# A change to a kernel

A Trainium2 kernel in raw Bass. Each change is traced through the code before it is run; then its result is given, and at the end why.

## The inputs

The reference program's inputs, by name, type and shape:

~~~text
L0_attn_a_x: float32 [2, 2048, 256]
L0_attn_a_Wq: float32 [256, 1024]
L0_attn_a_Wk: float32 [256, 1024]
L0_attn_a_Wv: float32 [256, 1024]
L0_attn_a_Wo: float32 [1024, 256]
L0_attn_a_bo: float32 [256]
L0_attn_b_W_q: float32 [256, 256]
L0_attn_b_W_k: float32 [256, 256]
L0_attn_b_W_v: float32 [256, 256]
L0_attn_b_W_o: float32 [256, 256]
L0_attn_b_log_c: float32 []
L0_attn_b_beta: float32 []
L0_attn_b_attention_bias: float32 []
L0_ffn_W_lin: float32 [256, 256]
L0_ffn_b_lin: float32 [256]
L0_ffn_gate_w: float32 [8, 256]
L0_ffn_left: float32 [8, 256, 4]
L0_ffn_right: float32 [8, 4, 256]
~~~

## The kernel

This version passes the check below. Parts that the changes do not touch are left out, as marked.

~~~python
from contextlib import ExitStack
import concourse.bass as bass
from concourse import mybir
F32 = mybir.dt.float32
F32R = mybir.dt.float32r
BF16 = mybir.dt.bfloat16
U32 = mybir.dt.uint32
ALU = mybir.AluOpType
ACT = mybir.ActivationFunctionType
AX = mybir.AxisListType
P = 128
BATCH, SEQ, D = 2, 2048, 256
TB = SEQ // P
NT = BATCH * TB
KC = D // P
LN_EPS = 1e-5
BANK = 512
class Env:
    pass
def make_env(nc, ctx):
    e = Env()
    e.ctx = ctx
    e.X = ctx.enter_context(nc.sbuf_tensor("X", [P, NT, D], F32))
# ... lines 24 to 30 left out
def stage_load(nc, env, x):
    with ExitStack() as ctx:
# ... lines 33 to 37 left out
        def _(sp):
            for q in range(4):
                sl = slice(q * NT // 4, (q + 1) * NT // 4)
                sp.dma_start(env.X[:, sl, :], xv[:, sl, :]).then_inc(x_loaded, 16)
            sp.wait_ge(x_loaded, 64)
# ... lines 43 to 52 left out
def stage_ln_stats(nc, env, name):
    with ExitStack() as ctx:
# ... lines 55 to 57 left out
        step = env.ctx.enter_context(nc.semaphore(f"{name}_step"))
        var_done = env.ctx.enter_context(nc.semaphore(f"{name}_var_done"))
        std_done = env.ctx.enter_context(nc.semaphore(f"{name}_std_done"))
        block = ctx.enter_context(nc.Block())
        @block.vector
        def _(dve):
            with dve.Fori(0, NT) as t:
                nc.vector.bn_stats(stats[:, bass.ds(t, 1), :].rearrange("p a s -> p (a s)"),
                                   env.X[:, bass.ds(t, 1), :].rearrange("p a d -> p (a d)")).then_inc(stats_done, 1)
            dve.wait_ge(stats_done, NT)
            m0, v0, m1, v1 = (stats[:, :, i] for i in (1, 2, 4, 5))
            nc.vector.tensor_tensor(tmp[:, 0, :], m0, m1, ALU.add).then_inc(step, 1)
            nc.vector.tensor_tensor(tmp[:, 1, :], m0, m1, ALU.subtract).then_inc(step, 1)
            nc.vector.tensor_tensor(tmp[:, 2, :], v0, v1, ALU.add).then_inc(step, 1)
            dve.wait_ge(step, 3)
            nc.vector.tensor_scalar(env.mean[:, :], tmp[:, 0, :], 0.5, None, ALU.mult).then_inc(step, 1)
            nc.vector.tensor_tensor(tmp[:, 3, :], tmp[:, 1, :], tmp[:, 1, :], ALU.mult).then_inc(step, 1)
            dve.wait_ge(step, 5)
            nc.vector.tensor_scalar(tmp[:, 3, :], tmp[:, 3, :], D / 4.0, None, ALU.mult).then_inc(step, 1)
            dve.wait_ge(step, 6)
            nc.vector.tensor_tensor(tmp[:, 0, :], tmp[:, 2, :], tmp[:, 3, :], ALU.add).then_inc(var_done, 1)
            dve.wait_ge(std_done, 1)
            nc.vector.reciprocal(env.rstd[:, :], tmp[:, 1, :]).then_inc(step, 1)
            dve.wait_ge(step, 7)
        @block.scalar
        def _(act):
            act.wait_ge(var_done, 1)
            nc.scalar.activation(tmp[:, 1, :], tmp[:, 0, :], ACT.Sqrt, bias=env.ln_eps[:, 0:1],
                                 scale=1.0 / D).then_inc(std_done, 1)
E, R = 8, 4
NB_OUT = D + E + E * R
def stage_ffn(nc, env, name, w_cat, right_aug, out=None):
    RA = E * R + 1
    with ExitStack() as ctx:
        def sb(n, shape, dt=F32):
            return ctx.enter_context(nc.sbuf_tensor(f"{name}_{n}", shape, dt))
        def sem(n):
            return env.ctx.enter_context(nc.semaphore(f"{name}_{n}"))
# ... lines 96 to 99 left out
        xnT = sb("xnT", [P, 2, D])
# ... lines 101 to 115 left out
        passed = sem("passed")
        block = ctx.enter_context(nc.Block())
        def ps_xT(j):
            return env.psum[:, j * BANK:j * BANK + D]
        def ps_joint(j, a, b):
            return env.psum[:, (2 + j) * BANK + a:(2 + j) * BANK + b]
        def ps_tlT(j):
            return env.psum[0:RA, (4 + j) * BANK:(4 + j) * BANK + P]
        def tile_of_X(t):
            return env.X[:, bass.ds(t, 1), :].rearrange("p a d -> p (a d)")
        @block.sync
        def _(sp):
            sp.dma_start(wc[:, :, :], w_cat.rearrange("(c p) n -> p c n", p=P)).then_inc(w_loaded, 16)
            sp.dma_start(ra[:, :], right_aug).then_inc(w_loaded, 16)
            if out is not None:
                ov = out.rearrange("(t p) d -> p t d", p=P)
                for q in range(8):
                    n = NT // 8
                    sp.wait_ge(x_added, (q + 1) * n)
                    sp.dma_start(ov[:, q * n:(q + 1) * n, :], env.X[:, q * n:(q + 1) * n, :]).then_inc(stored, 16)
                sp.wait_ge(stored, 16 * 8)
# ... lines 137 to 143 left out
        def _(dve):
            n_chain = [0]
            def link(ins, per_iter, i, k):
                ins.then_inc(chain, 1)
                dve.wait_ge(chain, i * per_iter + k)
                dve.sem_inc(passed, 1)
            def normalize(t, j, first=False):
                if not first:
# ... lines 152 to 157 left out
            def route(t, j):
                dve.wait_ge(joint_done, t + 1)
                nc.vector.reduce_max(nmax[:, j:j + 1], ps_joint(j, D, D + E), AX.X, negate=True).then_inc(max_done, 1)
# ... lines 161 to 171 left out
                nc.vector.tensor_tensor(tl[:, j, 0:E * R].rearrange("p (e r) -> p e r", r=R),
                                        ps_joint(j, D + E, NB_OUT).rearrange("p (e r) -> p e r", r=R),
                                        wgt[:, j, 2, :].unsqueeze(2).to_broadcast([P, E, R]),
                                        ALU.mult).then_inc(tl_done, 1)
            def add(t, j):
                dve.wait_ge(lora_done, t + 1)
                nc.vector.tensor_tensor(tile_of_X(t), ps_joint(j, 0, D), tile_of_X(t), ALU.add).then_inc(x_added, 1)
            for j in range(2):
                nc.vector.tensor_scalar(xn[:, j, :], env.X[:, j, :], env.mean[:, j:j + 1], env.rstd[:, j:j + 1],
                                        ALU.subtract, ALU.mult).then_inc(xn_done, 1)
            with dve.Fori(0, NT // 2 - 1) as pair:
# ... lines 183 to 188 left out
            for j in range(2):
                route(NT - 2 + j, j)
            for j in range(2):
                dve.wait_ge(lora_done, NT - 1 + j)
                nc.vector.tensor_tensor(env.X[:, NT - 2 + j, :], ps_joint(j, 0, D), env.X[:, NT - 2 + j, :],
                                        ALU.add).then_inc(x_added, 1)
            dve.wait_ge(x_added, NT)
        @block.scalar
        def _(act):
# ... lines 198 to 200 left out
            def exps(t, j):
                act.wait_ge(max_done, t + 1)
                nc.scalar.activation(prob[:, j, :], ps_joint(j, D, D + E), ACT.Exp, bias=nmax[:, j:j + 1],
# ... lines 204 to 207 left out
            nc.scalar.preload_act_table_set("exp_and_others")
            with act.Fori(0, NT // 2) as pair:
# ... lines 210 to 217 left out
        def _(pe):
# ... lines 219 to 232 left out
            def lora(t, j):
                pe.wait_ge(tl_done, t + 1)
                pe.sem_inc(passed, 1)
                nc.tensor.transpose(ps_tlT(j), tl[:, j, :], env.ident[:, :]).then_inc(tlT_done, 1)
                pe.wait_ge(tlT_copied, t + 1)
                nc.tensor.matmul(ps_joint(j, 0, D), tlT[:, j, :], ra[:, :], start=False, stop=True,
# ... lines 239 to 245 left out
            with pe.Fori(1, NT // 2) as pair:
# ... lines 247 to 256 left out
NIB = SEQ // IB
SCALE = DH ** -0.5
NEG = -1e30
def stage_attn_a(nc, env, wqk, wv, wo, bo, slopes):
    UNITS = 2 * TB
    chunks, evacs = [], []
    for u in range(UNITS):
        n = (u // 2 + 1) * P
        chunks.append([(a, min(a + 2 * BANK, n)) for a in range(0, n, 2 * BANK)])
# ... lines 266 to 274 left out
    def count(flags, upto):
        return sum(flags[:upto])
    n_dve = count(on_dve, NEV)
# ... lines 278 to 281 left out
    with ExitStack() as ctx:
        def sb(n, shape, dt=F32):
            return ctx.enter_context(nc.sbuf_tensor(f"a_{n}", shape, dt))
        def sem(n):
            return env.ctx.enter_context(nc.semaphore(f"a_{n}"))
        xn = sb("xn", [P, 4, D])
        xnT = sb("xnT", [P, KC, SEQ])
        wqk_sb = sb("wqk", [P, 2, 2, KC, 2, DH])
        wv_sb = sb("wv", [P, KC, 2 * DH])
        wo_sb = sb("wo", [P, D])
        bo_sb = sb("bo", [P, D])
        slope_sb = sb("slope", [P, HA])
        iota_j = sb("iota_j", [P, SEQ])
        bias = sb("bias", [P, 2, SEQ])
        mask = sb("mask", [P, P], BF16)
        q_st = sb("q_st", [P, 2, SEQ], F32R)
        k_hi = sb("k_hi", [P, 2, SEQ], F32R)
        k_lo = sb("k_lo", [P, 2, SEQ], F32R)
        v_sb = sb("v", [P, TB, 2 * DH])
        srow = sb("srow", [P, ROWS, SEQ])
# ... lines 302 to 314 left out
        scores_done, max_done, nmax_done = sem("scores_done"), sem("max_done"), sem("nmax_done")
        exp_done, zinv_done, zrep_done = sem("exp_done"), sem("zinv_done"), sem("zrep_done")
        probT_done, act_evac, dve_evac = sem("probT_done"), sem("act_evac"), sem("dve_evac")
        zT_done, zT_copied, av_done, oT_done = sem("zT_done"), sem("zT_copied"), sem("av_done"), sem("oT_done")
        op_done, x_added = sem("op_done"), sem("x_added")
        passed = sem("passed")
        block = ctx.enter_context(nc.Block())
        def bank(i, a=0, b=BANK):
            return env.psum[:, i * BANK + a:i * BANK + b]
        def ps_scores(c, width):
            return env.psum[:, (c % 2) * 2 * BANK:(c % 2) * 2 * BANK + width]
        def evacuate(eng, copy, u, g, dve_side):
            h, it = u % 2, u // 2
            il = it % 2
            for i, (a, z) in enumerate(evacs[u]):
# ... lines 330 to 332 left out
                eng.wait_ge(probT_done, g * NEV + e + 1)
                if it % 2 == 0 and i == 0 or (it % 2 == 0 and count(on_dve, e) == count(on_dve, evac0[u]) and dve_side):
                    if it >= 2:
                        eng.wait_ge(av_done, g * NIB + it // 2)
                    else:
                        eng.wait_ge(av_done, g * NIB)
# ... lines 339 to 341 left out
        def _(sp):
            sp.dma_start(bo_sb[:, :], bo.to_broadcast([P, D])).then_inc(consts, 16)
            sp.dma_start(slope_sb[:, :], slopes.to_broadcast([P, HA])).then_inc(consts, 16)
            with sp.Fori(0, BATCH) as b:
                with sp.Fori(0, PAIRS) as hp:
                    g = b * PAIRS + hp
                    sp.wait_ge(proj_done, g * NPROJ)
                    for h in range(2):
                        for c in range(2):
                            sp.dma_start(wqk_sb[:, h, :, :, c, :],
                                         wqk[bass.ds(hp * 2 + h, 1)].rearrange("a p t c d -> p (a t) c d")
                                         ).then_inc(w_loaded, 16)
                    sp.dma_start(wv_sb[:, :, :], wv[bass.ds(hp, 1)].rearrange("a p c d -> p (a c) d")).then_inc(w_loaded, 16)
                    sp.wait_ge(op_done, g * NIB)
                    sp.dma_start(wo_sb[:, :], wo[bass.ds(hp, 1)].rearrange("a p d -> p (a d)")).then_inc(wo_loaded, 16)
        @block.gpsimd
        def _(pool):
            pool.iota(iota_j[:, :], pattern=[[1, SEQ]], base=0, channel_multiplier=0,
# ... lines 360 to 365 left out
        def _(dve):
            dve.wait_ge(consts, 32)
            dve.wait_ge(iota_done, 1)
            with dve.Fori(0, BATCH) as b:
                with dve.Fori(0, TB // 4) as quad:
                    for j in range(4):
                        t = b * TB + quad * 4 + j
                        dve.wait_ge(xT_done, (b * TB + quad * 4) * 1)
                        xt = env.X[:, bass.ds(t, 1), :].rearrange("p a d -> p (a d)")
                        nc.vector.tensor_scalar(xn[:, j, :], xt, env.mean[:, bass.ds(t, 1)],
                                                env.rstd[:, bass.ds(t, 1)], ALU.subtract, ALU.mult).then_inc(xn_done, 1)
                    for j in range(4):
                        t = b * TB + quad * 4 + j
                        xt = env.X[:, bass.ds(t, 1), :].rearrange("p a d -> p (a d)")
                        dve.wait_ge(xn_done, t + 1)
                        nc.vector.tensor_tensor(xt, xt, bo_sb[:, :], ALU.add).then_inc(x_added, 1)
                with dve.Fori(0, PAIRS) as hp:
                    g = b * PAIRS + hp
                    added = b * TB + TB + g * NIB
                    for h in range(2):
                        dve.wait_ge(max_done, g * NCH)
                        nc.vector.tensor_scalar(bias[:, h, :], iota_j[:, :], slope_sb[:, bass.ds(hp * 2 + h, 1)],
                                                -1.0 / SCALE, ALU.mult, ALU.mult).then_inc(bias_done, 1)
                    for v in range(NQK):
                        blk, h, t = v // 4, v // 2 % 2, v % 2
                        cols = slice(blk * BANK, (blk + 1) * BANK)
# ... lines 392 to 400 left out
                    for s in range(STEPS):
                        u = s
                        if u < UNITS:
# ... lines 404 to 408 left out
                            for i, (a, z) in enumerate(chunks[u]):
                                dve.wait_ge(scores_done, g * NCH + chunk0[u] + i + 1)
                                dve.sem_inc(passed, 1)
                                nc.vector.tensor_tensor_reduce(
                                    out=srow[:, row, a:z], in0=ps_scores(chunk0[u] + i, z - a), in1=bias[:, h, a:z],
                                    scale=1.0, scalar=-3e38, op0=ALU.add, op1=ALU.max,
# ... lines 415 to 432 left out
                        for ib in range(NIB):
                            if av_step[ib] + 1 == s:
                                dve.wait_ge(av_done, g * NIB + ib + 1)
# ... lines 436 to 442 left out
                            if op_step[ib] + 1 == s:
                                dve.wait_ge(op_done, g * NIB + ib + 1)
                                dve.wait_ge(x_added, added + ib)
                                xt = env.X[:, bass.ds(b * TB + 2 * ib, 2), :].rearrange("p a d -> p (a d)")
# ... lines 447 to 451 left out
        def _(act):
            nc.scalar.preload_act_table_set("exp_and_others")
            with act.Fori(0, BATCH) as b:
                with act.Fori(0, TB // 4) as quad:
                    for c in range(KC):
                        k = (b * (TB // 4) + quad) * KC + c
                        act.wait_ge(xT_done, (b * TB + quad * 4 + 4))
                        nc.scalar.activation(xnT[:, c, bass.ds(quad * BANK, BANK)], bank(4 + c), ACT.Copy
                                             ).then_inc(xT_copied, 1)
                with act.Fori(0, PAIRS) as hp:
                    g = b * PAIRS + hp
                    act.wait_ge(av_done, g * NIB)
# ... lines 464 to 467 left out
                    act.wait_ge(scores_done, g * NCH)
                    for v in range(NQK):
                        blk, h, t = v // 4, v // 2 % 2, v % 2
                        cols = slice(blk * BANK, (blk + 1) * BANK)
# ... lines 472 to 474 left out
                    for s in range(STEPS):
                        if 0 <= s - 1 < UNITS:
# ... lines 477 to 479 left out
                            nc.scalar.activation(srow[:, u % ROWS, 0:n], srow[:, u % ROWS, 0:n], ACT.Exp,
                                                 bias=nmax[:, u:u + 1], scale=SCALE,
                                                 accum_out=zsum[:, u:u + 1]).then_inc(exp_done, 1)
                        for ib in range(NIB):
                            if av_step[ib] == s:
                                act.wait_ge(av_done, g * NIB + ib + 1)
                                act.wait_ge(oT_done, g * NIB + ib)
                                nc.scalar.activation(zT[:, :], bank(6 + ib % 2, IB, BANK), ACT.Copy).then_inc(zT_copied, 1)
# ... lines 488 to 490 left out
        def _(pe):
            pe.wait_ge(mask_done, 2)
            with pe.Fori(0, BATCH) as b:
                with pe.Fori(0, TB // 4) as quad:
# ... lines 495 to 502 left out
                pe.sem_inc(passed, 1)
                with pe.Fori(0, PAIRS) as hp:
# ... lines 505 to 514 left out
                    for v in range(NQK):
# ... lines 516 to 520 left out
                        for c in range(KC):
                            last = nc.tensor.matmul(bank((NV + v) % 4),
                                                    wqk_sb[:, h, t, c, :, :].rearrange("p a d -> p (a d)"),
                                                    xnT[:, c, blk * BANK:(blk + 1) * BANK],
# ... lines 525 to 527 left out
                    def scores(u):
                        it, h = u // 2, u % 2
                        rows = slice(it * P, (it + 1) * P)
                        for i, (a, z) in enumerate(chunks[u]):
# ... lines 532 to 534 left out
                            for s0 in range(a, z, BANK):
                                s1 = min(s0 + BANK, z)
                                o = ps_scores(c, 2 * BANK)[:, s0 - a:s1 - a]
# ... lines 538 to 544 left out
                            last.then_inc(scores_done, 1)
                    def transposes(u):
                        pe.wait_ge(exp_done, g * UNITS + u + 1)
                        for i, (a, z) in enumerate(evacs[u]):
                            e = evac0[u] + i
                            p = e - 2
                            if p >= 0:
                                if on_dve[p]:
                                    pe.wait_ge(dve_evac, g * n_dve + count(on_dve, p + 1))
                                else:
                                    pe.wait_ge(act_evac, g * n_act + p + 1 - count(on_dve, p + 1))
# ... lines 556 to 562 left out
                    def product_with_v(ib):
# ... lines 564 to 574 left out
                        pe.wait_ge(dve_evac, g * n_dve + count(on_dve, e))
                        pe.wait_ge(act_evac, g * n_act + e - count(on_dve, e))
# ... lines 577 to 582 left out
                        last.then_inc(av_done, 1)
# ... lines 584 to 602 left out
HB, DB = 16, 16
GUARD = 1e-5
FLOOR = 1e-12
AUG = DB + 2
SPLITS = 7
Q_PARTS, K_PARTS = "hmlhmhl", "hmlmhlh"
KST = SPLITS * AUG
# ... lines 610 to 628 stand in the diff
        w_in = y_ring[:, 3, 0:KC * 3 * D].rearrange("p (c n) -> p c n", c=KC)
        sq = a_ring[:, 0, 0:2 * 3 * D].rearrange("p (j n) -> p j n", j=2)
        osq = y_ring[:, 0:2, :].rearrange("p a n -> p (a n)")
        oT = y_ring[:, 2, 0:2 * D].rearrange("p (j n) -> p j n", j=2)
        wo_sb = y_ring[:, 3, 0:KC * D].rearrange("p (c n) -> p c n", c=KC)
        ra_rep = sb("ra_rep", [P, 2, SEQ])
        qT = sb("qT", [KST, 2, SEQ], BF16)
        kT = sb("kT", [KST, 2, SEQ], BF16)
        v_aug = sb("v_aug", [P, 2, TB, 32])
# ... lines 638 to 640 left out
        arr = sb("arr", [P, 4, TB * HB])
        o_sb = sb("o_sb", [P, BANK])
        zinv = sb("zinv", [P, TB])
        sc = sb("sc", [P, 24])
        NS_Q, E_K, EN_K, CAP_K = range(4)
        tmp = a_ring[:, 0, :].rearrange("p (i n) -> p i n", n=TB * HB)
        nsq = a_ring[:, 1, 0:3 * TB * HB].rearrange("p (i n) -> p i n", n=TB * HB)
        ons = a_ring[:, 2, 0:3 * TB * HB].rearrange("p (i n) -> p i n", n=TB * HB)
        raT = a_ring[:, 3, 0:2 * P].rearrange("p (c k) -> p c k", c=2)
# ... lines 650 to 656 stand in the diff
        block = ctx.enter_context(nc.Block())
        def bank(i, a=0, b=BANK):
            return env.psum[:, i * BANK + a:i * BANK + b]
        def half_ps(j):
            return env.psum[:, j * 2 * BANK:(j + 1) * 2 * BANK]
        (LOGC, BETA, C, SC, NEG_S, SHIFT, XMAX, ONE, MINUS1, C2, NEG_C) = range(11)
        def col(i, n=1):
# ... lines 664 to 679 stand in the diff
                sp.wait_ge(S["ra_stored"], (b + 1) * 16)
                def load_ra(h, j):
                    g = b * HB + h
                    if not (isinstance(h, int) and h < 2):
                        sp.wait_ge(S["scores_read"], (g - 1) * 2 * NCHK)
                    else:
                        sp.wait_ge(S["scores_read"], b * HB * 2 * NCHK)
                    src = ra_scratch[bass.ds(b, 1)].rearrange("a (t h) k -> (a h) t k", h=HB)[bass.ds(h, 1)]
                    sp.dma_start(ra_rep[:, j, :].rearrange("p (t k) -> p t k", k=P), src.to_broadcast([P, TB, P])
                                 ).then_inc(S[f"ra_loaded{j}"], 16)
                load_ra(0, 0)
                load_ra(1, 1)
                with sp.Fori(0, HB // 2 - 1) as i:
                    load_ra(i * 2 + 2, 0)
# ... lines 694 to 699 stand in the diff
            nc.gpsimd.memset(v_aug[:, :, :, :], 0.0).then_inc(S["zeroed"], 1)
# ... lines 701 to 713 stand in the diff
                def of(i):
                    return arr[:, i, :].rearrange("p (t h) -> p t h", h=HB)[:, :, bass.ds(h, 1)]
                def toks(i):
# ... lines 717 to 726 stand in the diff
                step(nc.gpsimd.memset(aug[:, 0, :, DB + 1:AUG], 1.0))
                step(nc.gpsimd.tensor_copy(aug[:, 1, :, 0:DB], toks(1)))
                step(nc.gpsimd.tensor_copy(aug[:, 1, :, DB:DB + 1], of(E_K)))
                step(nc.gpsimd.tensor_copy(aug[:, 1, :, DB + 1:AUG], of(EN_K)))
                sync()
                pool.wait_ge(S["grpT_done"], g * 4)
                pool.sem_inc(S["passed"], 1)
                a2 = aug[:, :, :, :].rearrange("p a t d -> p (a t) d")
                s2 = stack[:, :, :, :, :].rearrange("p a t s d -> p (a t) s d")
                for i in range(3):
                    step(nc.gpsimd.tensor_copy(s2[:, :, i, :], a2))
                    sync()
                    if i < 2:
                        step(nc.gpsimd.tensor_tensor(a2, a2, s2[:, :, i, :], ALU.subtract))
                        sync()
                for i, order in enumerate((Q_PARTS, K_PARTS)):
                    for n_s in range(3, SPLITS):
                        step(nc.gpsimd.tensor_copy(stack[:, i, :, n_s, :], stack[:, i, :, "hml".index(order[n_s]), :]))
# ... lines 745 to 758 stand in the diff
            def link(ins):
                n_chain[0] += 1
                ins.then_inc(S["chain"], 1)
                dve.wait_ge(S["chain"], n_chain[0])
            T = 11
            dve.sem_inc(S["sum_done"], A_RING)
            dve.wait_ge(S["scal_loaded"], 16)
            link(nc.vector.memset(col(ONE), 1.0))
            link(nc.vector.memset(col(MINUS1), -1.0))
# ... lines 768 to 787 left out
            link(nc.vector.tensor_scalar(col(NEG_S), col(T + 3), -1.0, None, ALU.mult))
            link(nc.vector.tensor_scalar(col(SHIFT), col(T + 3), MAX_DIST / 2, None, ALU.mult))
# ... lines 790 to 803 left out
            def t3(x):
                return x.rearrange("p t (h d) -> p t h d", d=DB)
            with dve.Fori(0, BATCH) as b:
                base[0], base[1] = b * FACTORS + n0, 0
                dve.wait_ge(S["x_added"], b * TB)
                for t in range(TB):
                    if t >= 4:
                        dve.wait_ge(S["xT_done"], b * TB + t - 3)
                    nc.vector.tensor_scalar(xn[:, t % 4, :], env.X[:, bass.ds(b * TB + t, 1), :].rearrange("p a d -> p (a d)"),
                                            env.mean[:, bass.ds(b * TB + t, 1)], env.rstd[:, bass.ds(b * TB + t, 1)],
                                            ALU.subtract, ALU.mult).then_inc(S["xn_done"], 1)
                nh = nsq.rearrange("p a (t h) -> p a t h", h=HB)
                for t in range(TB):
                    dve.wait_ge(S["sq_done"], b * TB + t + 1)
                    nc.vector.reduce_sum(nh[:, :, t, :], sq[:, t % 2, :].rearrange("p (a h d) -> p a h d", a=3, d=DB),
                                         AX.X).then_inc(S["nsq_done"], 1)
# ... lines 820 to 840 left out
                for i, f in enumerate((3, 4, 2)):
                    dst = tok[:, i, :, :].rearrange("p t n -> p (t n)").rearrange("p (n d) -> p n d", d=DB)
                    chained(nc.vector.tensor_tensor(dst, dst, tmp[:, f, :].unsqueeze(2).to_broadcast([P, TB * HB, DB]),
                                                    ALU.mult))
                dve.sem_inc(S["factors_done"], 1)
                def root_sum(g, k):
# ... lines 847 to 853 stand in the diff
                    dve.wait_ge(S["sum_done"], g * NCHK + k + 1)
                    for s in range(2):
                        dve.wait_ge(S["scores_done"], g * 2 * NCHK + 2 * k + s + 1)
                        nc.vector.scalar_tensor_tensor(out=a[:, s * HALF:(s + 1) * HALF],
                                                       in0=ra_rep[:, j, s * HALF:(s + 1) * HALF], scalar=cap[:, j, k:k + 1],
                                                       in1=half_ps(s), op0=ALU.min, op1=ALU.mult).then_inc(S["scores_read"], 1)
                def clamp(g, k):
                    a = a_ring[:, slot(A_RING, k), :]
                    dve.wait_ge(S["scores_read"], g * 2 * NCHK + 2 * k + 2)
                    nc.vector.tensor_scalar(a, a, 1.0, 1.0 + GUARD, ALU.add, ALU.max).then_inc(S["a_ready"], 1)
# ... lines 864 to 867 left out
                def out_copy(g):
                    dve.wait_ge(S["av_done"], av((g + 1) * NCHK))
                    dve.wait_ge(S["oT_done"], g)
                    nc.vector.tensor_copy(o_sb[:, :], out_bank(g_par)).then_inc(S["o_copied"], 1)
                def out_scale(g, h):
# ... lines 873 to 875 left out
                    nc.vector.reciprocal(z.unsqueeze(3), o[:, :, :, DB:DB + 1]).then_inc(S["arr_freed"], 1)
                    dve.wait_ge(S["arr_freed"], g + 1)
                    for i in range(4):
                        dst = t3(tok[:, 0, 4 * i:4 * i + 4, :])[:, :, bass.ds(h, 1), :].rearrange("p t a d -> p t (a d)")
                        last = nc.vector.tensor_tensor(dst, o[:, i, :, 0:DB],
                                                       z[:, i, :].unsqueeze(2).to_broadcast([P, 4, DB]), ALU.mult)
                        last.then_inc(S["o_done"], 1)
                def out_bank(par):
                    return bank(4 + par)
                for i in range(4):
                    group_copied(b * HB, i, 0)
                dve.wait_ge(S["grp_copied"], b * HB * 4 + 4)
                def head(h, j, first, last):
# ... lines 889 to 900 stand in the diff
                        if not first and k == 11:
                            out_scale(g - 1, h - 1)
# ... lines 903 to 908 stand in the diff
                    head(i * 2 + 2, 0, False, False)
                head(HB - 1, 1, False, True)
                g = b * HB + HB
                for k in range(NCHK - D_LAG, NCHK):
                    root_sum(g, k - NCHK)
                g_par = 1
                out_copy(g - 1)
                out_scale(g - 1, HB - 1)
                dve.wait_ge(S["o_done"], g * 4)
                o_all = tok[:, 0, :, :].rearrange("p t n -> p (t n)")
                dve.wait_ge(S["av_done"], av(g * NCHK))
                nc.vector.tensor_tensor(osq, o_all, o_all, ALU.mult).then_inc(S["osq_done"], 1)
                dve.wait_ge(S["osq_done"], b + 1)
                nc.vector.reduce_sum(ons[:, 0, :], osq.rearrange("p (n d) -> p n d", d=DB), AX.X).then_inc(S["osum_done"], 1)
                dve.wait_ge(S["oroot_done"], b + 1)
                chained(nc.vector.tensor_scalar(ons[:, 1, :], ons[:, 1, :], col(SC), 1e-30, ALU.mult, ALU.max))
                chained(nc.vector.reciprocal(ons[:, 0, :], ons[:, 1, :]))
                chained(nc.vector.tensor_scalar(ons[:, 1, :], ons[:, 0, :], col(XMAX), 1.0, ALU.mult, ALU.min))
                o3 = o_all.rearrange("p (n d) -> p n d", d=DB)
                nc.vector.tensor_tensor(o3, o3, ons[:, 1, :].unsqueeze(2).to_broadcast([P, TB * HB, DB]), ALU.mult
# ... lines 929 to 934 stand in the diff
                    chained(nc.vector.tensor_copy(col(T + 10), col(ONE)))
                assert base[1] == FACTORS, base[1]
                dve.wait_ge(S["x_added"], (b + 1) * TB)
        @block.scalar
        def _(act):
            act.wait_ge(S["gz_done"], 1)
            T = 11
            nc.scalar.activation(col(T + 2, 2), col(T, 2), ACT.Exp).then_inc(S["scal"], 1)
            act.wait_ge(S["scal"], 1)
            nc.scalar.activation(col(T + 4, 2), col(T + 2, 2), ACT.Ln, bias=col(ONE)).then_inc(S["scal"], 1)
            act.wait_ge(S["gz_done"], 2)
            nc.scalar.activation(col(SC), col(C), ACT.Sqrt).then_inc(S["scal"], 1)
            act.wait_ge(S["gz_done"], 3)
            nc.scalar.activation(col(T + 9), col(T + 7), ACT.Ln).then_inc(S["scal"], 1)
            with act.Fori(0, BATCH) as b:
                act.wait_ge(S["x_added"], b * TB)
                for q in range(TB // 4):
                    act.wait_ge(S["xT_done"], b * TB + 4 * q + 4)
                    for c in range(KC):
                        nc.scalar.activation(xnT[:, c, q * BANK:(q + 1) * BANK], bank(4 + c), ACT.Copy
                                             ).then_inc(S["xT_copied"], 1)
                for t in range(TB):
                    act.wait_ge(S["proj_done"], b * TB + t + 1)
                    ps = half_ps(t % 2)[:, 0:3 * D]
                    if t >= 2:
                        act.wait_ge(S["nsq_done"], b * TB + t - 1)
                    nc.scalar.activation(sq[:, t % 2, :], ps, ACT.Square).then_inc(S["sq_done"], 1)
                    nc.scalar.activation(tok[:, :, t, :], ps.rearrange("p (a n) -> p a n", a=3), ACT.Copy
                                         ).then_inc(S["tok_copied"], 1)
                act.wait_ge(S["nsq_done"], (b + 1) * TB)
                nc.scalar.activation(tmp[:, 0:3, :], nsq, ACT.Sqrt).then_inc(S["root_all"], 1)
                act.wait_ge(S["x_all"], b + 1)
                nc.scalar.activation(tmp[:, 3:5, :], tmp[:, 0:2, :], ACT.Tanh).then_inc(S["th_all"], 1)
# ... lines 968 to 1002 stand in the diff
                for t in range(TB):
                    act.wait_ge(S["loT_done"], b * TB + t + 1)
                    if t >= 2:
                        act.wait_ge(S["out_done"], b * TB + t - 1)
                    nc.scalar.activation(oT[:, t % 2, :], bank(t % 2, 0, D), ACT.Copy).then_inc(S["loT_copied"], 1)
        @block.tensor
        def _(pe):
            pe.sem_inc(S["av_done"], Y_RING)
            with pe.Fori(0, BATCH) as b:
# ... lines 1012 to 1021 left out
                for t in range(TB):
                    if t >= 2:
                        pe.wait_ge(S["tok_copied"], b * TB + t - 1)
                    for a, z in ((0, BANK), (BANK, 3 * D)):
# ... lines 1026 to 1044 left out
                def scores(g, k, j, first):
                    for s in range(2):
                        n = g * 2 * NCHK + 2 * k + s
                        if first and k == 0:
                            pe.wait_ge(S["scores_read"], g * 2 * NCHK)
                        elif k > 0:
                            pe.wait_ge(S["scores_read"], n - 1)
                        else:
                            pe.wait_ge(S["scores_read"], g * 2 * NCHK - (1 - s))
                        for i in range(2):
                            cs = slice(s * HALF + i * BANK, s * HALF + (i + 1) * BANK)
                            last = nc.tensor.matmul(half_ps(s)[:, i * BANK:(i + 1) * BANK], kT[:, j, k * P:(k + 1) * P],
                                                    qT[:, j, cs], start=True, stop=True)
                        last.then_inc(S["scores_done"], 1)
# ... lines 1059 to 1068 stand in the diff
                    return g_first[0] if g_first[0] is not None else g - 1
                g_first = [None]
                def out_transposes(g):
                    pe.wait_ge(S["o_copied"], g + 1)
                    for c in range(4):
                        last = nc.tensor.transpose(bank(6, c * P, (c + 1) * P), o_sb[:, c * P:(c + 1) * P], env.ident[:, :])
                    last.then_inc(S["oT_done"], 1)
                for i in range(4):
                    group(b * HB, i, 0)
                pe.wait_ge(S["grp_copied"], b * HB * 4 + 4)
                def head(h, j, first, last):
                    g = b * HB + h
                    for k in range(NCHK):
                        scores(g, k, j, first)
                        if k >= AV_LAG:
                            g_first[0] = b * HB if first else None
                            product(g, k - AV_LAG, j)
                            g_first[0] = None
                        elif not first:
                            product(g - 1, k + NCHK - AV_LAG, 1 - j)
                        if not first and k == 10:
                            out_transposes(g - 1)
                        if not last and 12 <= k < 16:
                            if k == 12:
                                pe.wait_ge(S["o_done"], g * 4)
                                pe.wait_ge(S["scores_read"], g * 2 * NCHK)
                            group(g + 1, k - 12, 1 - j)
                    if not last:
                        pe.wait_ge(S["grp_copied"], (g + 2) * 4)
                        pe.sem_inc(S["passed"], 1)
                head(0, 0, True, False)
                with pe.Fori(0, HB // 2 - 1) as i:
                    head(i * 2 + 1, 1, False, False)
                    head(i * 2 + 2, 0, False, False)
                head(HB - 1, 1, False, True)
                g = b * HB + HB
                for k in range(NCHK - AV_LAG, NCHK):
# ... lines 1106 to 1109 left out
                for t in range(TB):
# ... lines 1111 to 1117 left out
                    if t >= 2:
                        pe.wait_ge(S["x_added"], b * TB + t - 1)
                    for c in range(KC):
                        last = nc.tensor.matmul(bank(2 + t % 2, 0, D), oT[:, t % 2, c * P:(c + 1) * P], wo_sb[:, c, :],
                                                start=(c == 0), stop=(c == KC - 1))
                    last.then_inc(S["out_done"], 1)
# ... lines 1124 to 1129 stand in the diff
        stage_ln_stats(nc, env, "ln0")
        stage_attn_a(nc, env, wqk, wv, wo, bo, slopes)
# ... lines 1132 to 1138 stand in the diff
    import numpy as np
    import concourse.bacc as _bacc
    from concourse.bass_utils import run_bass_kernel_spmd as _run
    i = {k[3:]: np.asarray(v) for k, v in inputs.items()}
    wqk = np.stack([i[n].reshape(KC, P, HA, DH).transpose(2, 1, 0, 3) for n in ("attn_a_Wq", "attn_a_Wk")], 2)
    base = np.float32((2.0 ** 8) ** (1.0 / HA))
    slopes = (np.float32(1.0) / base ** np.arange(1, HA + 1, dtype=np.float32)).reshape(1, HA)
    arrays = {
        "x": i["attn_a_x"].reshape(BATCH * SEQ, D),
        "wqk": wqk,
        "wv": i["attn_a_Wv"].reshape(KC, P, PAIRS, 2 * DH).transpose(2, 1, 0, 3),
        "wo": i["attn_a_Wo"].reshape(PAIRS, 2 * DH, D),
        "bo": i["attn_a_bo"].reshape(1, D),
        "slopes": slopes,
        "w_cat": np.concatenate([i["ffn_W_lin"].T, i["ffn_gate_w"].T, i["ffn_left"].transpose(1, 0, 2).reshape(D, E * R)], 1),
        "right_aug": np.concatenate([i["ffn_right"].reshape(E * R, D), i["ffn_b_lin"].reshape(1, D)], 0),
        "w_qkv": np.concatenate([i["attn_b_W_q"].T, i["attn_b_W_k"].T, i["attn_b_W_v"].T], 1),
        "w_o": i["attn_b_W_o"].T,
# ... lines 1157 to 1160 left out
    for name, a in arrays.items():
        a = np.ascontiguousarray(a)
        fed[f"in_{name}_dram"] = a
        args[name] = nc.dram_tensor(f"in_{name}_dram", a.shape, F32, kind="ExternalInput").ap()
    args["out"] = nc.dram_tensor("out_0_dram", (BATCH * SEQ, D), F32, kind="ExternalOutput").ap()
    program(nc, **args)
    r = _run(nc, [fed], core_ids=[0])
    return r.results[0]["out_0_dram"].reshape(BATCH, SEQ, D)
~~~

## The check

Each version is built for the chip and then run in the instruction-level simulator with its race detector on. The run must end, and the outputs must be finite and agree with the reference within bounds. A version can fail by a data race, a semaphore race, a deadlock, NaN or inf, wrong values, a read of memory that it has not written, or a refusal by the build. The simulator fills memory that was never written with NaN and refuses most reads of bytes that still belong to an earlier tile.

## Change 1, to the kernel above

~~~diff
--- before.py
+++ after.py
@@ -610,19 +610,21 @@
 COLS = SEQ
 NCHK = TB
 HALF = COLS // 2
-A_RING, Y_RING = 4, 4
+A_RING, Y_RING = 4, 8
 BATCHED = 4
-AV_LAG = 6
+SQUARES = "PDAAPDDAPDAAPDDA"
+AV_LAG = Y_RING + 1
 D_LAG = 4
 MAX_DIST = 14.4
-def stage_attn_b(nc, env, w_qkv, w_o, scalars, ra_scratch):
+def stage_attn_b(nc, env, w_qkv, w_o, scalars, ra_scratch, x_scratch):
     with ExitStack() as ctx:
         def sb(n, shape, dt=F32):
             return ctx.enter_context(nc.sbuf_tensor(f"b_{n}", shape, dt))
         def sem(n):
             return env.ctx.enter_context(nc.semaphore(f"b_{n}"))
         tok = sb("tok", [P, 3, TB, D])
-        y_ring = sb("y_ring", [P, Y_RING, COLS])
+        y_ring = sb("y_ring", [P, Y_RING // 2, COLS])
+        x_ring = env.X[:, :, :].rearrange("p t d -> p (t d)").rearrange("p (s n) -> p s n", n=COLS)
         a_ring = sb("a_ring", [P, A_RING, COLS])
         xnT = y_ring[:, 0:KC, :]
         xn = y_ring[:, 2, :].rearrange("p (j d) -> p j d", d=D)[:, 0:4, :]
@@ -650,7 +652,7 @@
         names = ("scal_loaded scal chain w_loaded wo_loaded zeroed xn_done xT_done xT_copied proj_done tok_copied "
                  "sq_done nsq_done root_all x_all th_all ra_done raT_done raT_copied ra_stored ra_loaded0 ra_loaded1 factors_done "
                  "pool_step stack_done grpT_done grp_copied "
-                 "scores_done scores_read a_ready sq_chunk root_done sum_done ln_done w_done av_done "
+                 "x_saved x_back v_ready scores_done scores_read a_ready sq_A sq_D sq_P root_done sum_done ln_done w_done av_done "
                  "o_copied oT_done o_done osq_done osum_done oroot_done o_scaled loT_done loT_copied out_done "
                  "x_added gz_done arr_freed passed").split()
         S = {n: sem(n) for n in names}
@@ -664,16 +666,32 @@
             return sc[:, i:i + n]
         def slot(ring, k):
             return k % ring
+        def y_slot(k):
+            s = k % Y_RING
+            return y_ring[:, s, :] if s < Y_RING // 2 else x_ring[:, s - Y_RING // 2, :]
         def av(n):
             return n + Y_RING
         def summed(n):
             return n + A_RING
+        def squared(g, k):
+            return g * SQUARES.count(SQUARES[k]) + SQUARES[:k].count(SQUARES[k])
+        def square_by(eng, engine, name, g, k):
+            if SQUARES[k] != name:
+                return
+            eng.wait_ge(S["a_ready"], g * NCHK + k + 1)
+            eng.wait_ge(S["av_done"], g * NCHK + k + 1)
+            a = a_ring[:, slot(A_RING, k), :]
+            engine.tensor_tensor(y_slot(k), a, a, ALU.mult).then_inc(S["sq_" + name], 1)
         @block.sync
         def _(sp):
             sp.dma_start(sc[:, LOGC:BETA + 1], scalars.to_broadcast([P, 2])).then_inc(S["scal_loaded"], 16)
             with sp.Fori(0, BATCH) as b:
                 sp.wait_ge(S["x_added"], b * TB)
                 sp.dma_start(w_in, w_qkv.rearrange("(c p) n -> p c n", p=P)).then_inc(S["w_loaded"], 16)
+                xs = x_scratch.rearrange("(t p) d -> p t d", p=P)
+                for q in range(4):
+                    ts = slice(q * NT // 4, (q + 1) * NT // 4)
+                    sp.dma_start(xs[:, ts, :], env.X[:, ts, :]).then_inc(S["x_saved"], 16)
                 sp.wait_ge(S["raT_copied"], b + 1)
                 sp.dma_start(ra_scratch[bass.ds(b, 1)].rearrange("a (c p) k -> p (a c) k", p=P), raT
                              ).then_inc(S["ra_stored"], 16)
@@ -694,6 +712,12 @@
                     load_ra(i * 2 + 3, 1)
                 sp.wait_ge(S["av_done"], av((b + 1) * HB * NCHK))
                 sp.dma_start(wo_sb, w_o.rearrange("(c p) n -> p c n", p=P)).then_inc(S["wo_loaded"], 16)
+                sp.wait_ge(S["x_saved"], (b + 1) * 64)
+                for q in range(4):
+                    ts = slice(q * NT // 4, (q + 1) * NT // 4)
+                    sp.dma_start(env.X[:, ts, :], xs[:, ts, :]).then_inc(S["x_back"], 16)
+                sp.wait_ge(S["x_back"], (b + 1) * 64)
+                sp.sem_inc(S["passed"], 1)
         @block.gpsimd
         def _(pool):
             count = [0]
@@ -701,13 +725,17 @@
             pool.wait_ge(S["zeroed"], 1)
             nc.gpsimd.memset(v_aug[:, :, :, DB:DB + 1], 1.0).then_inc(S["zeroed"], 1)
             pool.wait_ge(S["zeroed"], 2)
-            PREP = 21
-            def prep(b, h, j):
+            PREP = 20
+            def prep(b, h, j, squares=False):
                 g = b * HB + h
+                todo = [k for k in range(NCHK) if SQUARES[k] == "P"] if squares else []
+                every = PREP // max(len(todo), 1)
                 n = [0]
                 def step(ins):
                     n[0] += 1
                     ins.then_inc(S["pool_step"], 1)
+                    if todo and n[0] % every == 0:
+                        square_by(pool, nc.gpsimd, "P", g - 1, todo.pop(0))
                 def sync():
                     pool.wait_ge(S["pool_step"], g * PREP + n[0])
                     pool.sem_inc(S["passed"], 1)
@@ -717,10 +745,8 @@
                     return tok[:, i, :, :].rearrange("p t (h d) -> p t h d", d=DB)[:, :, bass.ds(h, 1), :].rearrange(
                         "p t a d -> p t (a d)")
                 if not (isinstance(h, int) and h < 2):
-                    pool.wait_ge(S["av_done"], av((g - 1) * NCHK))
                     pool.wait_ge(S["scores_read"], (g - 1) * 2 * NCHK)
                     pool.sem_inc(S["passed"], 1)
-                step(nc.gpsimd.tensor_copy(v_aug[:, j, :, 0:DB], toks(2)))
                 step(nc.gpsimd.tensor_copy(cap[:, j, :].unsqueeze(2), of(CAP_K)))
                 step(nc.gpsimd.tensor_copy(aug[:, 0, :, 0:DB], toks(0)))
                 step(nc.gpsimd.tensor_copy(aug[:, 0, :, DB:DB + 1], of(NS_Q)))
@@ -745,14 +771,24 @@
                 sync()
                 assert n[0] == PREP, n[0]
                 pool.sem_inc(S["stack_done"], 1)
+                if not (isinstance(h, int) and h < 2):
+                    pool.wait_ge(S["av_done"], av((g - 1) * NCHK))
+                    pool.sem_inc(S["passed"], 1)
+                nc.gpsimd.tensor_copy(v_aug[:, j, :, 0:DB], toks(2)).then_inc(S["v_ready"], 1)
+                while todo:
+                    square_by(pool, nc.gpsimd, "P", g - 1, todo.pop(0))
             with pool.Fori(0, BATCH) as b:
                 pool.wait_ge(S["factors_done"], b + 1)
                 pool.sem_inc(S["passed"], 1)
                 prep(b, 0, 0)
-                prep(b, 1, 1)
+                pool.wait_ge(S["x_saved"], (b + 1) * 64)
+                pool.sem_inc(S["passed"], 1)
+                prep(b, 1, 1, squares=True)
                 with pool.Fori(0, HB // 2 - 1) as i:
-                    prep(b, i * 2 + 2, 0)
-                    prep(b, i * 2 + 3, 1)
+                    prep(b, i * 2 + 2, 0, squares=True)
+                    prep(b, i * 2 + 3, 1, squares=True)
+                for k in range(NCHK):
+                    square_by(pool, nc.gpsimd, "P", b * HB + HB - 1, k)
         @block.vector
         def _(dve):
             n_chain = [0]
@@ -847,7 +883,7 @@
                     n = g * NCHK + k
                     dve.wait_ge(S["root_done"], n + 1)
                     kk = k % NCHK
-                    y = y_ring[:, slot(Y_RING, kk), :]
+                    y = y_slot(kk)
                     nc.vector.tensor_tensor(y, a_ring[:, slot(A_RING, kk), :], y, ALU.add).then_inc(S["sum_done"], 1)
                 def argument(g, k, j):
                     a = a_ring[:, slot(A_RING, k), :]
@@ -889,12 +925,13 @@
                     nonlocal g_par
                     g = b * HB + h
                     dve.wait_ge(S[f"ra_loaded{j}"], (g - j) * 8 + 16)
-                    dve.wait_ge(S["pool_step"], g * 21 + 21)
+                    dve.wait_ge(S["pool_step"], g * 20 + 20)
                     for k in range(NCHK):
                         if k >= D_LAG or not first:
                             root_sum(g, k - D_LAG)
                         argument(g, k, j)
                         clamp(g, k)
+                        square_by(dve, nc.vector, "D", g, k)
                         if not first and k == 9:
                             g_par = 1 - j
                             out_copy(g - 1)
@@ -903,6 +940,7 @@
                         if not last and 12 <= k < 16:
                             group_copied(g + 1, k - 12, 1 - j)
                 g_par = 0
+                dve.wait_ge(S["x_saved"], (b + 1) * 64)
                 head(0, 0, True, False)
                 with dve.Fori(0, HB // 2 - 1) as i:
                     head(i * 2 + 1, 1, False, False)
@@ -929,6 +967,7 @@
                                         ).then_inc(S["o_scaled"], 1)
                 for t in range(TB):
                     dve.wait_ge(S["out_done"], b * TB + t + 1)
+                    dve.wait_ge(S["x_back"], (b + 1) * 64)
                     xt = env.X[:, bass.ds(b * TB + t, 1), :].rearrange("p a d -> p (a d)")
                     nc.vector.tensor_tensor(xt, bank(2 + t % 2, 0, D), xt, ALU.add).then_inc(S["x_added"], 1)
                 while base[1] < FACTORS:
@@ -968,35 +1007,45 @@
                 act.wait_ge(S["raT_done"], b + 1)
                 nc.scalar.activation(raT, bank(6, 0, 2 * P).rearrange("p (c k) -> p c k", c=2), ACT.Copy
                                      ).then_inc(S["raT_copied"], 1)
-                def head(g):
-                    for n in range(NCHK // BATCHED):
-                        ks = list(range(n * BATCHED, (n + 1) * BATCHED))
-                        def y(k):
-                            return y_ring[:, slot(Y_RING, k), :]
-                        def square(k):
-                            act.wait_ge(S["a_ready"], g * NCHK + k + 1)
-                            act.wait_ge(S["av_done"], g * NCHK + k + 1)
-                            nc.scalar.activation(y(k), a_ring[:, slot(A_RING, k), :], ACT.Square).then_inc(S["sq_chunk"], 1)
-                        def root(k):
-                            act.wait_ge(S["sq_chunk"], g * NCHK + k + 1)
-                            nc.scalar.activation(y(k), y(k), ACT.Sqrt, bias=col(MINUS1)).then_inc(S["root_done"], 1)
-                        def log(k):
-                            act.wait_ge(S["sum_done"], summed(g * NCHK + k + 1))
-                            nc.scalar.activation(y(k), y(k), ACT.Ln).then_inc(S["ln_done"], 1)
-                        def weight(k):
-                            act.wait_ge(S["ln_done"], g * NCHK + k + 1)
-                            nc.scalar.activation(y(k), y(k), ACT.Exp, bias=col(SHIFT), scale=col(NEG_S)
-                                                 ).then_inc(S["w_done"], 1)
-                        for first, second in ((square, root), (log, weight)):
-                            if first is log:
-                                nc.scalar.preload_act_table_set("natural_log_exp_and_others")
-                            for i, k in enumerate(ks):
-                                first(k)
-                                if i:
-                                    second(ks[i - 1])
-                            second(ks[-1])
-                with act.Fori(0, HB) as h:
-                    head(b * HB + h)
+                def square(g, k):
+                    if SQUARES[k] != "A":
+                        return
+                    act.wait_ge(S["a_ready"], g * NCHK + k + 1)
+                    act.wait_ge(S["av_done"], g * NCHK + k + 1)
+                    nc.scalar.activation(y_slot(k), a_ring[:, slot(A_RING, k), :], ACT.Square).then_inc(S["sq_A"], 1)
+                def root(g, k):
+                    act.wait_ge(S["sq_" + SQUARES[k]], squared(g, k) + 1)
+                    nc.scalar.activation(y_slot(k), y_slot(k), ACT.Sqrt, bias=col(MINUS1)).then_inc(S["root_done"], 1)
+                def log(g, k):
+                    act.wait_ge(S["sum_done"], summed(g * NCHK + k + 1))
+                    nc.scalar.activation(y_slot(k), y_slot(k), ACT.Ln).then_inc(S["ln_done"], 1)
+                def weight(g, k):
+                    act.wait_ge(S["ln_done"], g * NCHK + k + 1)
+                    nc.scalar.activation(y_slot(k), y_slot(k), ACT.Exp, bias=col(SHIFT), scale=col(NEG_S)
+                                         ).then_inc(S["w_done"], 1)
+                def batch(first, second, g, n):
+                    ks = range(n * BATCHED, (n + 1) * BATCHED)
+                    for k in ks:
+                        first(g, k)
+                        if k > ks[0]:
+                            second(g, k - 1)
+                    second(g, ks[-1])
+                def roots(g, n):
+                    batch(square, root, g, n)
+                def weights(g, n):
+                    nc.scalar.preload_act_table_set("natural_log_exp_and_others")
+                    batch(log, weight, g, n)
+                NB = NCHK // BATCHED
+                act.wait_ge(S["x_saved"], (b + 1) * 64)
+                roots(b * HB, 0)
+                with act.Fori(0, HB - 1) as h:
+                    for n in range(NB):
+                        roots(b * HB + h + (n + 1) // NB, (n + 1) % NB)
+                        weights(b * HB + h, n)
+                for n in range(NB):
+                    if n + 1 < NB:
+                        roots(b * HB + HB - 1, n + 1)
+                    weights(b * HB + HB - 1, n)
                 g = b * HB + HB
                 act.wait_ge(S["osum_done"], b + 1)
                 nc.scalar.activation(ons[:, 1, :], ons[:, 0, :], ACT.Sqrt).then_inc(S["oroot_done"], 1)
@@ -1059,10 +1108,11 @@
                 def product(g, k, j):
                     pe.wait_ge(S["w_done"], g * NCHK + k + 1)
                     if k == 0:
+                        pe.wait_ge(S["v_ready"], g + 1)
                         pe.wait_ge(S["o_copied"], g_before(g))
                     for i in range(4):
                         last = nc.tensor.matmul(bank(4 + j)[32 * i:32 * i + 32, :], v_aug[:, j, k, :],
-                                                y_ring[:, slot(Y_RING, k), i * BANK:(i + 1) * BANK],
+                                                y_slot(k)[:, i * BANK:(i + 1) * BANK],
                                                 start=(k == 0), stop=(k == NCHK - 1), skip_group_check=True)
                     last.then_inc(S["av_done"], 1)
                 def g_before(g):
@@ -1124,6 +1174,7 @@
                 pe.wait_ge(S["x_added"], (b + 1) * TB)
 def program(nc, x, wqk, wv, wo, bo, slopes, w_cat, right_aug, w_qkv, w_o, scalars, out):
     ra_scratch = nc.dram_tensor("ra_scratch", (BATCH, TB * HB, P), F32).ap()
+    x_scratch = nc.dram_tensor("x_scratch", (BATCH * SEQ, D), F32).ap()
     with ExitStack() as ctx:
         env = make_env(nc, ctx)
         stage_load(nc, env, x)
@@ -1132,7 +1183,7 @@
         stage_ln_stats(nc, env, "ln1")
         stage_ffn(nc, env, "ffn0", w_cat, right_aug)
         stage_ln_stats(nc, env, "ln2")
-        stage_attn_b(nc, env, w_qkv, w_o, scalars, ra_scratch)
+        stage_attn_b(nc, env, w_qkv, w_o, scalars, ra_scratch, x_scratch)
         stage_ln_stats(nc, env, "ln3")
         stage_ffn(nc, env, "ffn1", w_cat, right_aug, out=out)
 def kernel(**inputs):
~~~

### Trace

1. The diff, hunk by hunk.
 - Constants: `Y_RING` goes from 4 to 8, `AV_LAG` from 6 to `Y_RING + 1` = 9, and `SQUARES` is new.
 - `y_ring` keeps 4 slots. `x_ring` views `env.X` as 4 more.
 - Semaphores: `x_saved`, `x_back`, `v_ready`, `sq_A/D/P` replace `sq_chunk`.
 - Helpers: `y_slot`, `squared`, `square_by`.
 - SP saves X to `x_scratch` and restores it.
 - Pool: `PREP` goes from 21 to 20, squares are interleaved into `step`, and the `v_aug` copy moves after `stack_done`.
 - DVE: `y_slot`, the `pool_step` wait at 20 per head, D squares, waits on `x_saved` and `x_back`.
 - ACT: roots run one batch ahead of weights.
 - PE: `v_ready` wait, `y_slot`.
 - `program`: the scratch tensor.

2. Shapes and space. X holds 32*256 = 8192 floats per partition, which is 4 slots of 2048. `y_slot(0..3)` lies in `y_ring`, `y_slot(4..7)` in X. `y_ring` stays [P, 4, 2048], so SBUF does not grow.

3. Could X be overwritten before it is saved? ACT waits `x_saved >= (b+1)*64` before `roots(b*HB, 0)`, DVE before `head(0, ...)`, and Pool before `prep(b, 1, 1, squares=True)`. Four DMAs of 16 each give 64 per batch, so the wait needs the full count. The Trainium skill says that only the full count means that the data landed, and 64 is the full total. The xn reads of X in batch b are earlier on DVE and feed the projections that precede `factors_done`. Closed.

4. Restore. SP waits `av_done >= av((b+1)*HB*NCHK)`, that is, all products of the batch, before writing X. DVE waits `x_back >= (b+1)*64` before adding. In b = 1 the save waits `x_added >= 16`, and SP has passed `x_back >= 64`. The scratch is ordered both ways.

5. Operands. Pool squares use `tensor_tensor` on SBUF only, which GpSimd may do. Each core handles its own partitions. `a_ready` and `av_done` are waited on before each square. Squares do not increment `pool_step`, so the `sync()` counts stay right.

6. The count of PREP. Printed steps: cap, aug q, NS_Q, memset, aug k, E_K, EN_K make 7. The split loop gives 3 copies and 2 subtracts, 5 more, total 12. The two orders give 4 copies each, total 20. This agrees with `PREP = 20` and with DVE's `g * 20 + 20`.

7. Slot release. `av_done` starts at 8 through `pe.sem_inc(S["av_done"], Y_RING)`. The wait `g*16 + k + 1` thus asks that product k-8 is done. For k = 0..7 of head 0 it is free; k = 8 asks product 0; k = 12 asks 13 - 8 = 5 products, that is products 0..4.

8. When does PE issue those? `if k >= AV_LAG: product(g, k - AV_LAG, j)` with 9: product 0 at k = 9, product 3 at k = 12, product 4 at k = 13. PE runs its queue in program order, so product 4 comes after everything of iteration 12, including `group(g + 1, k - 12, 1 - j)` with i = 0.

9. DVE squares against this schedule. k = 9 asks product 1, which PE issues at k = 10 after scores 10. Those need `scores_read >= 19` and 20, given by `argument(9)`, which precedes `square_by` of 9. k = 13 asks product 5 (PE k = 14, after scores 14, which need argument 13). k = 14 asks product 6 (PE k = 15). Each scores call depends on an argument already issued, so DVE alone does not close a cycle. `out_copy(g-1)` comes after square 9 while `out_transposes` comes after product 1 on PE; also no cycle.

10. ACT: `roots(.., 1)` precedes `weights(.., 0)`. Roots 4..7 need a_ready 8, and so sums 0..3, which need roots 0..3; fine. Roots 8..11 run after weights 0..3. Square 11 asks product 3 at PE k = 12, whose scores need argument 11, which needs sum 7 and root 7. No cycle on ACT.

11. Pool squares. `todo` is the P places of the string: k = 0, 4, 8, 12. `every = 20 // 4` = 5, so pops come after steps 5, 10, 15 and 20. Step 20 is the last copy of the `for i, order` loop, so the square of k = 12 is issued inside `step`, before `assert n[0] == PREP` and before `pool.sem_inc(S["stack_done"], 1)`. The `while todo` tail finds nothing left.

12. Run prep(b, 1, 1) in batch 0: g = 1, squares for head 0. After step 20 Pool waits `a_ready >= 13` and `av_done >= 13`. The second means product 4 of head 0, issued by PE at k = 13 of head 0. Before that, PE at k = 12 issues `group(1, 0, 1)`, the transposes of the stack that prep 1 builds. What does `group` wait for? Its body is left out. `stack_done` has no printed waiter, and it is the signal that follows the completed stack. A `pool_step` wait counted by 21 per head would have had to change in the diff, as DVE's did, and `group` is untouched. So `group(1, ..)` depends on `stack_done >= 2`.

13. The cycle: Pool holds `stack_done` = 1 until product 4; PE holds product 4 until `stack_done` = 2. Could something else raise `av_done` past 8 + 4 = 12? Only `product` increments it, and products 0..3 are the last before the group of k = 12. Could the square be skipped? No, `SQUARES[12]` is "P". Step 15's square of k = 8 asks product 0 at PE k = 9, so that one passes; only the last pop is caught.

14. The remaining places. `v_ready` is incremented after `stack_done`, and PE waits for it at product 0, k = 9 of the next head; harmless by itself. The `v_aug` wait `av((g-1)*NCHK)` asks products of head g-2, which end at PE k = 8 of head g-1. DVE would then stop too at `group_copied(1, 0, 1)`, or at square 13. No earlier stop or unordered access was found up to head 0, k = 12.

15. Weighing: the save and restore of X is the riskiest new access, and `x_saved`, `av_done` and `x_back` close it. The wait cycle in head 0 does not depend on timing; it rests on the unseen wait inside `group`, which `stack_done` strongly implies. Without that wait the transposes would race with the stack. The forecast is a hang in the first head of stage b.

Verdict before the run: it deadlocks (chance of passing: 6 in 100).

### Result

The version deadlocked.

~~~text
DeadlockException: Deadlock detected!
simulate(): machine quiescent with 10 timeline(s) still parked — deadlock:
  Core 0: PE waits for PL, PL waits for PE.
  The program has branches, so an instruction said to be still to come may never run.
  Core 0: PE is stuck at I-7006 (RegisterAlu, just before kernel.py:1092): b_stack_done (Sem184) is 1 and must be >= 2. PL I-3781 (EventSemaphore, just before kernel.py:777) adds 1 on each pass of its loop, and PL is stuck in that loop at I-3860; 3 more instructions would add to it.
  Core 0: PL is stuck at I-3860 (TensorTensor, kernel.py:684): b_av_done (Sem200) is 12 and must be >= 13. PE I-6950 (Matmult, kernel.py:1114) adds 1 on each pass of its loop, and PE is stuck in that loop at I-7006; 63 more instructions would add to it.
  Core 0: DVE is stuck at I-4836 (TensorCopy, kernel.py:903): b_grpT_done (Sem185) is 4 and must be >= 5. PE I-6805 (Matmult, kernel.py:1092) adds 1 on each pass of its loop, and PE is stuck in that loop at I-7006; 15 more instructions would add to it.
  Core 0: ACT is stuck at I-6279 (Activation, kernel.py:1018): b_sq_P (Sem195) is 
~~~

## Trying a fix

Step 13, with 11 and 12, found it: PE lacks `b_stack_done` 2 (is 1), Pool lacks `b_av_done` 13 (is 12), and DVE's `b_grpT_done` 5 follows. ACT's line is cut after `b_sq_P`. The last pop must follow `stack_done`; the existing tail can issue it there.

~~~diff
--- before.py
+++ after.py
@@ -735,5 +735,5 @@
                     n[0] += 1
                     ins.then_inc(S["pool_step"], 1)
-                    if todo and n[0] % every == 0:
+                    if todo and n[0] % every == 0 and n[0] < PREP:
                         square_by(pool, nc.gpsimd, "P", g - 1, todo.pop(0))
                 def sync():
~~~

Pops remain after steps 5, 10 and 15; the k = 12 square moves to `while todo`, after `stack_done` and the `v_aug` copy. That copy waits only for products PE issues by k = 8 of the current head, so PE can pass the k = 12 group and reach product 4. Counts and space stay unchanged. Later heads, the batch switch and the X restore have not yet run, and left-out waits may hide another fault. Chance of passing: 84 in 100.

The patched version passed the check.

The run confirms that moving the last pop behind `stack_done` ends the hang, and that later heads, the batch switch and the restore of X pass the check; the patched version was not run on a chip. It cures the fault: the squares stay on Pool. Given up is the k = 12 square's place among the preparation steps; it now also follows the `v_aug` copy, an order that its data does not need.

## Why change 1 failed

The rule comes from the code: what a producer does before its final signal may not wait for work that the consumer issues only after waiting for that signal.

Before the change Pool squared nothing. The only products that its preparation waited for were those of head g - 2, which with `AV_LAG` 6 end at k = 5 of head g - 1, well before the groups at k = 12.

A chip that holds each stream at its wait would hang too: the increment that each wait needs stands behind the other wait, in the other engine's stream.

The trace in hindsight. The deciding steps that hold are 11 to 13. Step 12 inferred the wait inside the left-out `group`; the message settles it as `stack_done`.

Step 14 left open whether DVE stops at `group_copied(1, 0, 1)` or at square 13; its wait for `b_grpT_done` 5 points to the first, which comes earlier on DVE.

The failing run stopped in head 0 of batch 0, after the first save of X and before any restore.

To carry over. When work that waits on a consumer's progress is interleaved into a producer's preparation, compute for each wait inserted ahead of the preparation's final signal which work of the consumer satisfies it, and check that this work does not come after the consumer's own wait on that signal.
